# A change to a kernel

A Trainium2 kernel in Tile for eight cores. Each change is traced through the code before it is run; then its result is given, and at the end why.

## The inputs

From the reference program:

~~~python
kernel_name = 'mk_adj_resnorm_d4_adj_r2_9e31ba'
~~~

The reference program's inputs, by name, type and shape, before any split over the cores:

~~~text
x: bfloat16 [4096, 64]
adj: bfloat16 [4096, 4096]
L0_gnn_W: bfloat16 [64, 64]
L0_gnn_b: bfloat16 [64]
L1_gnn_W: bfloat16 [64, 64]
L1_gnn_att_self: bfloat16 [8, 8]
L1_gnn_att_neigh: bfloat16 [8, 8]
L1_gnn_bias: bfloat16 [8, 8]
L2_gnn_weight: bfloat16 [4, 64, 64]
~~~

## The kernel

This version passes the check below.

~~~python
from concourse import mybir, bass
BF = mybir.dt.bfloat16
F32 = mybir.dt.float32
AF = mybir.ActivationFunctionType
ALU = mybir.AluOpType
AX = mybir.AxisListType
ET = mybir.EngineType
CORES = [list(range(8))]
RCL = 1.0e13
N_ACT, N_POOL = 100, 40
EVACS = {2 * k + 1: (3 + (k + 1) // 2, (k + 1) % 2) for k in range(9)}
DMA_JT = [jt for jt in range(3, 32) if jt % 4 != 1]
FILL_AHEAD, ADD_AHEAD = 7, 4
EARLY = {jt: 1 for jt in DMA_JT if jt < 8}
BIG = 1.0e30
def input_shard_spec():
    return {"x": (("core_a", "core_b", "hbm"), None)}
def plan_units():
    plan, a_done, p_done = [], 0, 0
    for jt in range(32):
        a_want = 4 if jt < 4 or jt > 30 else 16 + (N_ACT - 20) * (jt - 3) / 27 - a_done
        n_act = max(0, min(4, round(a_want)))
        a_done += n_act
        p_want = N_POOL * min(1.0, (jt + 1.5) / 28) - p_done
        n_pool = max(0, min(4, round(p_want))) if jt < 29 else 0
        p1 = min(n_pool, 4 - n_act)
        p0 = 0 if jt in DMA_JT else n_pool - p1
        p_done += p0 + p1
        plan.append((n_act, p0, p1))
    return plan
def kernel(tc, ins, outs):
    nc = tc.nc
    x, adj, out = ins["x"], ins["adj"], outs[0]
    V, S, G, T, SP = nc.vector, nc.scalar, nc.gpsimd, nc.tensor, nc.sync
    with tc.sbuf_pool(name="big", bufs=1) as big, tc.sbuf_pool(name="small", bufs=1) as sm, \
         tc.psum_pool(name="pa", bufs=1) as psa, tc.psum_pool(name="pb", bufs=5) as psb, \
         tc.manual_schedule(engines={ET.PE, ET.DVE, ET.Activation, ET.Pool, ET.SP}):
        wf_cm = tc.sbuf_pool(name="wf", bufs=1)
        wfp = wf_cm.__enter__()
        acp_cm = tc.sbuf_pool(name="acp", bufs=1)
        acp = acp_cm.__enter__()
        S.preload_act_table_set("natural_log_exp_and_others")
        a_n = [big.tile([128, 4, 512], BF, name=f"a_n{R}") for R in range(8)]
        at = [big.tile([128, 4, 512], BF, name=f"at{R}") for R in range(8)]
        ac = [acp.tile([128, 4, 512], BF, name=f"ac{R}") for R in range(8)]
        pid = SP.partition_id()
        adjc = adj[:, bass.ds(pid * 512, 512)].rearrange("(r p t) j -> p r t j", p=128, t=4)
        adjr = adj[bass.ds(pid * 512, 512), :].rearrange("(p t) j -> p t j", t=4)
        xb0 = sm.tile([128, 4, 64], BF, name="xb0")
        S.dma_start(out=xb0[:], in_=x[:, :].rearrange("(p t) f -> p t f", t=4))
        w0 = sm.tile([64, 64], BF, name="w0")
        S.dma_start(out=w0[:], in_=ins["L0_gnn_W"][:, :])
        w1 = sm.tile([64, 80], BF, name="w1")
        S.dma_start(out=w1[:, 0:64], in_=ins["L1_gnn_W"][:, :])
        for R in range(8):
            SP.dma_start(out=ac[R][:], in_=adjc[:, R, :, :])
        for R in range(2):
            SP.dma_start(out=a_n[R][:], in_=adjr[:, :, R * 512:(R + 1) * 512])
        asn = sm.tile([64, 2], BF, name="asn")
        G.dma_start(out=asn[:, 0:1], in_=ins["L1_gnn_att_self"][:, :].rearrange("h d -> (h d)").unsqueeze(1))
        G.dma_start(out=asn[:, 1:2], in_=ins["L1_gnn_att_neigh"][:, :].rearrange("h d -> (h d)").unsqueeze(1))
        b0 = sm.tile([128, 64], BF, name="b0")
        G.dma_start(out=b0[:], in_=ins["L0_gnn_b"][:].unsqueeze(0).to_broadcast((128, 64)))
        b1 = sm.tile([1, 64], BF, name="b1")
        G.dma_start(out=b1[:], in_=ins["L1_gnn_bias"][:, :].rearrange("h d -> (h d)").unsqueeze(0))
        w2 = sm.tile([128, 4, 64], BF, name="w2")
        for half in range(2):
            G.dma_start(out=w2[64 * half:64 * half + 64, :, :], in_=ins["L2_gnn_weight"][:, :, :].rearrange("k i o -> i k o"))
        ident = sm.tile([128, 128], BF, name="ident")
        V.memset(ident[:], 1.0)
        hm = sm.tile([64, 8], F32, name="hm")
        V.memset(hm[:], 1.0)
        G.affine_select(out=ident[:], in_=ident[:], pattern=[[-1, 128]], compare_op=ALU.is_equal, fill=0.0, base=0, channel_multiplier=1)
        G.affine_select(out=hm[:], in_=hm[:], pattern=[[-8, 8]], compare_op=ALU.is_ge, fill=0.0, base=0, channel_multiplier=1)
        G.affine_select(out=hm[:], in_=hm[:], pattern=[[8, 8]], compare_op=ALU.is_ge, fill=0.0, base=7, channel_multiplier=-1)
        eps = sm.tile([128, 1], F32, name="eps")
        V.memset(eps[:], 1e-5)
        nbig = sm.tile([128, 1], F32, name="nbig")
        V.memset(nbig[:], -BIG)
        ones = sm.tile([128, 128], BF, name="ones")
        V.memset(ones[:], 1.0)
        zeros = sm.tile([128, 512], BF, name="zeros")
        V.memset(zeros[:], 0.0)
        sel = sm.tile([128, 4, 9], BF, name="sel")
        V.tensor_copy(out=sel[:], in_=ident[:].rearrange("p (q e) -> p q e", q=4)[:, :, 0:9])
        xwf = sm.tile([128, 4, 64], F32, name="xwf")
        xg = [[sm.tile([128, 8, 2, 64], BF, name=f"xg{i}{hf}") for hf in range(2)] for i in range(3)]
        xo = sm.tile([128, 8, 4, 64], BF, name="xo")
        gth = sm.tile([128, 8, 4, 8], BF, name="gth")
        gv = sm.tile([128, 8, 4, 144], BF, name="gv")
        def half(tl, hf):
            return tl[:, 2 * hf:2 * hf + 2, :]
        pools = [sm]
        def small(name, shape, dt=F32):
            return pools[-1].tile(shape, dt, name=name)
        wcount = [0]
        def warm(n):
            if n <= 0:
                return
            wcount[0] += 1
            pw = psb.tile([128, 512], F32, name="pt")
            for _ in range(n):
                T.matmul(pw[:], lhsT=ident[:], rhs=zeros[:], start=True, stop=True)
        def ln_stats(xin, st, mv):
            for t in range(4):
                V.bn_stats(out=st[:, t, :], in_=xin[:, t, :])
            for t in range(4):
                V.bn_aggr(out=mv[:, t, :], in_=st[:, t, :])
        def ln_rstd(mv, rs):
            S.activation(out=rs[:], in_=mv[:, :, 1], func=AF.Ln, bias=eps[:])
            S.activation(out=rs[:], in_=rs[:], func=AF.Exp, scale=-0.5)
        def ln_apply(xin, mean, rs, o, hf):
            for t in (2 * hf, 2 * hf + 1):
                V.tensor_scalar(out=o[:, t, :], in0=xin[:, t, :], scalar1=mean(t), scalar2=rs[:, t:t + 1], op0=ALU.subtract, op1=ALU.mult)
        shared = [gth[:], gv[:], xo[:]] + [g[:] for pair in xg for g in pair]
        with tc.collective(replica_groups=CORES, shared_outs=shared, sems=14) as cc:
            sems = list(cc.sems)
            def ag(o, i):
                s = sems.pop()
                inc = cc.remote_dma_broadcast_einops(o, i, remote_sem=s, repeat="R P T F -> S P R T F")
                cc.wait_inc(s, inc, acquire=[o])
            pwt = psa.tile([64, 64], BF, name="b0")
            T.transpose(pwt[:], w1[:, 0:64], ident[0:64, 0:64])
            wt = small("wt", [64, 64], BF)
            V.tensor_copy(out=wt[:], in_=pwt[:])
            pxt = psa.tile([64, 512], BF, name="b0")
            for t in range(4):
                T.transpose(pxt[:, t * 128:(t + 1) * 128], xb0[:, t, :], ident[:])
            xt0 = small("xt0", [64, 512], BF)
            V.tensor_copy(out=xt0[:], in_=pxt[:])
            pxw = psa.tile([128, 4, 64], F32, name="b1")
            for t in range(4):
                T.matmul(pxw[:, t, :], lhsT=xt0[:, t * 128:(t + 1) * 128], rhs=w0[:], start=True, stop=True)
            V.tensor_copy(out=xwf[:], in_=pxw[:])
            asel = small("asel", [64, 16], BF)
            V.tensor_tensor(out=asel[:, 0:8], in0=hm[:], in1=asn[:, 0:1].to_broadcast((64, 8)), op=ALU.mult)
            V.tensor_tensor(out=asel[:, 8:16], in0=hm[:], in1=asn[:, 1:2].to_broadcast((64, 8)), op=ALU.mult)
            pwa = psa.tile([64, 16], F32, name="b1")
            T.matmul(pwa[:], lhsT=wt[:], rhs=asel[:], start=True, stop=True)
            V.tensor_copy(out=w1[:, 64:80], in_=pwa[:])
            wrep = small("wrep", [64, 8, 128], BF)
            V.tensor_copy(out=wrep[:], in_=w1[:, 64:72].unsqueeze(2).to_broadcast((64, 8, 128)))
            b1x = small("b1x", [1, 4, 80], BF)
            V.memset(b1x[:], 0.0)
            V.tensor_copy(out=b1x[:, :, 0:64], in_=b1[:].unsqueeze(1).to_broadcast((1, 4, 64)))
            wc01 = small("wc01", [128, 64], BF)
            V.tensor_copy(out=wc01[0:64, :], in_=w2[0:64, 0, :])
            V.tensor_tensor(out=wc01[64:128, :], in0=w2[64:128, 1, :], in1=w2[64:128, 3, :], op=ALU.subtract)
            wc3 = small("wc3", [128, 64], BF)
            V.tensor_scalar(out=wc3[:], in0=w2[:, 3, :], scalar1=2.0, scalar2=None, op0=ALU.mult)
            pdeg = psa.tile([128, 4], F32, name="b2")
            T.matmul(pdeg[:], lhsT=ident[:], rhs=zeros[:, 0:4], start=True, stop=False, skip_group_check=True)
            for R in range(8):
                for u in range(4):
                    for t in range(4):
                        T.matmul(pdeg[:, t:t + 1], lhsT=ac[R][:, u, t::4], rhs=ones[:, 0:1], start=False, stop=R == 7 and u == 3, skip_group_check=True)
            deg = small("deg", [128, 4])
            msk = small("msk", [128, 4])
            dinv = small("dinv", [128, 4])
            zb = small("zb", [128, 4, 64], BF)
            V.tensor_scalar(out=deg[:], in0=pdeg[:], scalar1=1.0, scalar2=1e-18, op0=ALU.add, op1=ALU.max)
            V.tensor_scalar(out=msk[:], in0=pdeg[:], scalar1=-1.0, scalar2=None, op0=ALU.is_gt)
            S.activation(out=deg[:], in_=deg[:], func=AF.Ln)
            S.activation(out=deg[:], in_=deg[:], func=AF.Exp, scale=-0.5)
            V.tensor_tensor(out=xwf[:], in0=xwf[:], in1=msk[:].unsqueeze(2).to_broadcast((128, 4, 64)), op=ALU.mult)
            for hf in range(2):
                V.tensor_tensor(out=half(zb, hf), in0=half(xwf, hf), in1=deg[:, 2 * hf:2 * hf + 2].unsqueeze(2).to_broadcast((128, 2, 64)), op=ALU.mult)
                ag(xg[0][hf][:], half(zb, hf))
            V.tensor_tensor(out=dinv[:], in0=deg[:], in1=msk[:], op=ALU.mult)
            V.tensor_copy(out=a_n[2][:, 0, 0:1], in_=zb[:, 2, 0:1])
            for R in range(2, 8):
                SP.dma_start(out=a_n[R][:], in_=adjr[:, :, R * 512:(R + 1) * 512])
            def transposes(R, engs):
                for h2 in range(2):
                    pt = psb.tile([128, 2, 512], BF, name="pt")
                    for u in range(2):
                        for t in range(4):
                            T.transpose(pt[:, u, t * 128:(t + 1) * 128], a_n[R][:, t, 2 * h2 + u::4], ident[:])
                    if engs[h2] == "v":
                        V.tensor_copy(out=at[R][:, 2 * h2:2 * h2 + 2, :], in_=pt[:])
                    else:
                        S.copy(out=at[R][:, 2 * h2:2 * h2 + 2, :], in_=pt[:])
            for R in range(2):
                transposes(R, "va")
            wtiles = {}
            def new_fill(jt):
                wtiles[jt, 0] = wfp.tile([128, 4, 512], BF, name="wf", bufs=9)
                return wtiles[jt, 0]
            def minus_big(eng, jt, w, q):
                if eng is V:
                    V.tensor_scalar(out=w[:, q, :], in0=at[jt // 4][:, jt % 4, :], scalar1=1.0, scalar2=BIG, op0=ALU.subtract, op1=ALU.mult)
                else:
                    S.activation(out=w[:, q, :], in_=at[jt // 4][:, jt % 4, :], func=AF.Identity, scale=BIG, bias=nbig[:])
            for jt, by_act in EARLY.items():
                w = new_fill(jt)
                for q in range(4):
                    minus_big(S if q < by_act else V, jt, w, q)
            psum0 = [psa.tile([128, 2, 64], F32, name=f"b{1 + k}") for k in range(2)]
            for k in range(2):
                T.matmul(psum0[k][:].rearrange("p t f -> p (t f)"), lhsT=ident[:], rhs=half(zb, k).rearrange("p t f -> p (t f)"), start=True, stop=False, skip_group_check=True)
            for hf in range(2):
                for t in range(4):
                    for R in range(8):
                        for u in range(2):
                            T.matmul(psum0[t // 2][:, t % 2, :], lhsT=ac[R][:, 2 * hf + u, t::4], rhs=xg[0][hf][:, R, u, :], start=False, stop=hf == 1 and R == 7 and u == 1, skip_group_check=True)
            acp_cm.__exit__(None, None, None)
            h0 = small("h0", [128, 4, 64])
            x1b = small("x1b", [128, 4, 64], BF)
            x1f = small("x1f", [128, 4, 64])
            st0, mv0, rs0 = small("st0", [128, 4, 6]), small("mv0", [128, 4, 2]), small("rs0", [128, 4])
            def tr_half(R, h2, eng):
                pt = psb.tile([128, 2, 512], BF, name="pt")
                for u in range(2):
                    for t in range(4):
                        T.transpose(pt[:, u, t * 128:(t + 1) * 128], a_n[R][:, t, 2 * h2 + u::4], ident[:])
                (V.tensor_copy if eng == "v" else S.copy)(out=at[R][:, 2 * h2:2 * h2 + 2, :], in_=pt[:])
            for hf in range(2):
                V.tensor_tensor(out=half(h0, hf), in0=psum0[hf][:], in1=dinv[:, 2 * hf:2 * hf + 2].unsqueeze(2).to_broadcast((128, 2, 64)), op=ALU.mult)
                if hf:
                    V.bn_aggr(out=mv0[:, 0, :], in_=st0[:, 0, :])
                V.tensor_tensor(out=half(h0, hf), in0=half(h0, hf), in1=b0[:].unsqueeze(1).to_broadcast((128, 2, 64)), op=ALU.add)
                if hf:
                    V.bn_aggr(out=mv0[:, 1, :], in_=st0[:, 1, :])
                V.scalar_tensor_tensor(out=half(h0, hf), in0=half(h0, hf), scalar=0.0, in1=half(xb0, hf), op0=ALU.max, op1=ALU.add)
                for t in (2 * hf, 2 * hf + 1):
                    V.bn_stats(out=st0[:, t, :], in_=h0[:, t, :])
            for t in (2, 3):
                V.bn_aggr(out=mv0[:, t, :], in_=st0[:, t, :])
            tr_half(2, 0, "a")
            ln_rstd(mv0, rs0)
            tr_half(2, 1, "a")
            tr_half(3, 0, "a")
            acc = [psa.tile([128, 512], F32, name=("b0", "b1")[g]) for g in range(2)]
            for g in range(2):
                T.matmul(acc[g][:], lhsT=ident[:], rhs=zeros[:], start=True, stop=False, skip_group_check=True)
            po = psa.tile([128, 4, 72], F32, name="b2")
            T.matmul(po[:].rearrange("p t f -> p (t f)"), lhsT=ident[:], rhs=zeros[:, 0:288], start=True, stop=False, skip_group_check=True)
            pxt1 = psb.tile([64, 512], BF, name="pt")
            xt1 = small("xt1", [64, 512], BF)
            pf = psb.tile([128, 4, 80], F32, name="pt")
            T.matmul(pf[:].rearrange("p t f -> p (t f)"), lhsT=ones[0:1, :], rhs=b1x[:].rearrange("p t f -> p (t f)"), start=True, stop=False, skip_group_check=True)
            for hf in range(2):
                ln_apply(h0, lambda t: mv0[:, t, 0:1], rs0, x1b, hf)
                for t in (2 * hf, 2 * hf + 1):
                    T.transpose(pxt1[:, t * 128:(t + 1) * 128], x1b[:, t, :], ident[:])
            for hf in range(2):
                V.tensor_copy(out=xt1[:, 256 * hf:256 * hf + 256], in_=pxt1[:, 256 * hf:256 * hf + 256])
                for t in (2 * hf, 2 * hf + 1):
                    T.matmul(pf[:, t, :], lhsT=xt1[:, t * 128:(t + 1) * 128], rhs=w1[:], start=False, stop=True, skip_group_check=True)
            beta, rr, thf = small("beta", [128, 4, 8]), small("rr", [128, 4, 8]), small("thf", [128, 4, 8])
            payt = small("payt", [128, 4, 8], BF)
            payv = small("payv", [128, 4, 144], BF)
            S.activation(out=thf[:], in_=pf[:, :, 72:80], func=AF.Exp, scale=-0.8)
            S.activation(out=beta[:], in_=pf[:, :, 72:80], func=AF.Exp)
            S.activation(out=rr[:], in_=pf[:, :, 64:72], func=AF.Exp, scale=0.8)
            V.tensor_scalar(out=payt[:], in0=thf[:], scalar1=-1.0, scalar2=None, op0=ALU.mult)
            ag(gth[:], payt[:])
            diag = small("diag", [128, 4, 4, 128], BF)
            def make_diag(k):
                if k >= 2:
                    G.tensor_tensor(out=diag[:, :, k, :], in0=ident[:].unsqueeze(1).to_broadcast((128, 4, 128)), in1=rr[:, :, 4 + k:5 + k].to_broadcast((128, 4, 128)), op=ALU.mult)
                    return
                for t in range(4):
                    V.tensor_scalar(out=diag[:, t, k, :], in0=ident[:], scalar1=rr[:, t, 4 + k:5 + k], scalar2=None, op0=ALU.mult)
            rb = [sm.tile([128, 4, 512], BF, name=f"rb{g}") for g in range(2)]
            def rb_pe(g, q):
                pr = psb.tile([128, 512], F32, name="pt")
                T.matmul(pr[:], lhsT=wrep[:, 4 * g + q, :], rhs=xt1[:], start=True, stop=True)
                S.activation(out=rb[g][:, q, :], in_=pr[:], func=AF.Exp, scale=0.8)
            def rb_clamp(g):
                V.tensor_scalar(out=rb[g][:], in0=rb[g][:], scalar1=RCL, scalar2=1.0 / RCL, op0=ALU.min, op1=ALU.max)
            for q in range(4):
                rb_pe(0, q)
            for q in range(4):
                rb_pe(1, q)
            payV = payv[:, :, 0:72].rearrange("p t (h e) -> p t h e", e=9)
            payD = payv[:, :, 72:144].rearrange("p t (h e) -> p t h e", e=9)
            fv = pf[:, :, 0:64].rearrange("p t (h d) -> p t h d", d=8)
            V.tensor_tensor(out=payV[:, :, :, 0:8], in0=fv, in1=beta[:].unsqueeze(3).to_broadcast((128, 4, 8, 8)), op=ALU.mult)
            V.tensor_copy(out=payV[:, :, :, 8], in_=beta[:])
            V.tensor_scalar(out=rr[:], in0=rr[:], scalar1=RCL, scalar2=1.0 / RCL, op0=ALU.min, op1=ALU.max)
            make_diag(0)
            make_diag(1)
            G.tensor_tensor(out=payD, in0=payV, in1=thf[:].unsqueeze(3).to_broadcast((128, 4, 8, 9)), op=ALU.mult)
            ag(gv[:], payv[:])
            make_diag(2)
            make_diag(3)
            rb_clamp(0)
            wk_cm = tc.sbuf_pool(name="work", bufs=1)
            wk = wk_cm.__enter__()
            gthv = gth[:].rearrange("p r t h -> p (r t) h")
            def dve_ts(jt, g, qs):
                w = wtiles[jt, g]
                for q in qs:
                    src = w if g == 0 and jt in DMA_JT else rb[g]
                    V.tensor_scalar(out=w[:, q, :], in0=src[:, q, :], scalar1=gthv[:, jt, 4 * g + q:4 * g + q + 1], scalar2=0.0, op0=ALU.add, op1=ALU.max)
            def mask(jt, g, npool, n):
                w = wtiles[jt, g]
                a = at[jt // 4][:, jt % 4, :].unsqueeze(1)
                if npool:
                    G.tensor_tensor(out=w[:, 0:npool, :], in0=w[:, 0:npool, :], in1=a.to_broadcast((128, npool, 512)), op=ALU.mult)
                if n > npool:
                    V.tensor_tensor(out=w[:, npool:n, :], in0=w[:, npool:n, :], in1=a.to_broadcast((128, n - npool, 512)), op=ALU.mult)
            def act_unit(jt, k):
                pd = psb.tile([128, 512], F32, name="pt")
                for t in range(4):
                    T.matmul(pd[:, t * 128:(t + 1) * 128], lhsT=a_n[jt // 4][:, t, jt % 4::4], rhs=diag[:, t, k, :], start=True, stop=True)
                S.activation(out=wtiles[jt, 1][:, k, :], in_=pd[:], func=AF.Relu, bias=gthv[:, jt, 4 + k:5 + k])
            def final(jt, g):
                w = wtiles[jt, g]
                for q in range(4):
                    h = 4 * g + q
                    T.matmul(acc[g][32 * q:32 * q + 9, :], lhsT=gv[:, jt // 4, jt % 4, 9 * h:9 * h + 9], rhs=w[:, q, :], start=False, stop=False, skip_group_check=True, tile_position=(0, 32 * q))
            def delta(jt):
                for t in range(4):
                    T.matmul(po[:, t, :], lhsT=at[jt // 4][:, jt % 4, t * 128:(t + 1) * 128], rhs=gv[:, jt // 4, jt % 4, 72:144], start=False, stop=False, skip_group_check=True)
            def fill(jt):
                w = new_fill(jt)
                minus_big(V, jt, w, 0)
                SP.dma_start(out=w[:, 1:4, :], in_=w[:, 0:1, :].to_broadcast((128, 3, 512)))
            def add(jt):
                G.dma_start(out=wtiles[jt, 0][:], in_=rb[0][:], accum_op=ALU.add)
            plan = plan_units()
            todo, ready, deltas = [], [], list(range(32))
            for jt in range(FILL_AHEAD):
                if jt in DMA_JT and jt not in EARLY:
                    fill(jt)
            for jt in range(ADD_AHEAD):
                if jt in DMA_JT:
                    add(jt)
            for jt in range(32):
                n_act, p0, p1 = plan[jt]
                if jt + ADD_AHEAD in DMA_JT:
                    add(jt + ADD_AHEAD)
                ev = None
                if jt in EVACS:
                    R, h2 = EVACS[jt]
                    ev = psb.tile([128, 2, 512], BF, name="pt")
                    for u in range(2):
                        for t in range(4):
                            T.transpose(ev[:, u, t * 128:(t + 1) * 128], a_n[R][:, t, 2 * h2 + u::4], ident[:])
                for g in range(2):
                    if (jt, g) not in wtiles:
                        wtiles[jt, g] = wk.tile([128, 4, 512], BF, name=f"w{g}", bufs=4 + 2 * g)
                for k in range(4 - n_act, 4):
                    act_unit(jt, k)
                dma = jt in DMA_JT
                new = [] if dma else [(jt, 0, p0, 4)]
                if jt + FILL_AHEAD in DMA_JT and jt + FILL_AHEAD not in EARLY:
                    fill(jt + FILL_AHEAD)
                dve_ts(jt, 0, range(4))
                if jt == 0:
                    rb_clamp(1)
                if dma:
                    ready.append((jt, 0))
                if n_act < 4:
                    dve_ts(jt, 1, range(4 - n_act))
                    new.append((jt, 1, p1, 4 - n_act))
                else:
                    ready.append((jt, 1))
                if ev is not None:
                    V.tensor_copy(out=at[R][:, 2 * h2:2 * h2 + 2, :], in_=ev[:])
                for args in todo:
                    mask(*args)
                    ready.append(args[:2])
                todo = new
                if jt % 2 == 1:
                    while ready and ready[0][0] <= jt - (3 if jt < 31 else 2):
                        final(*ready.pop(0))
                    while deltas and deltas[0] <= (jt - 1 if jt < 27 else jt + 2):
                        delta(deltas.pop(0))
            for t in range(4):
                G.tensor_scalar(out=x1f[:, t, :], in0=h0[:, t, :], scalar1=mv0[:, t, 0:1], scalar2=rs0[:, t:t + 1], op0=ALU.subtract, op1=ALU.mult)
            for args in todo:
                mask(*args)
                ready.append(args[:2])
            for d in deltas:
                delta(d)
            for args in ready:
                final(*args)
            wk_cm.__exit__(None, None, None)
            wf_cm.__exit__(None, None, None)
            tail_cm = tc.sbuf_pool(name="tail", bufs=1)
            pools.append(tail_cm.__enter__())
            accs = [[small(f"accs{g}{hf}", [128, 256], BF) for hf in range(2)] for g in range(2)]
            h1 = small("h1", [128, 4, 64])
            x2f, x2b = small("x2f", [128, 4, 64]), small("x2b", [128, 4, 64], BF)
            st1, mv1, rs1 = small("st1", [128, 4, 6]), small("mv1", [128, 4, 2]), small("rs1", [128, 4])
            rden = small("rden", [128, 4, 8])
            for hf in range(2):
                (V.tensor_copy if hf == 0 else S.copy)(out=accs[0][hf][:], in_=acc[0][:, 256 * hf:256 * hf + 256])
            for hf in range(2):
                (V.tensor_copy if hf == 0 else S.copy)(out=accs[1][hf][:], in_=acc[1][:, 256 * hf:256 * hf + 256])
            for hf in range(2):
                for t in range(2):
                    for g in range(2):
                        T.matmul(po[:, 2 * hf + t, 36 * g:36 * g + 36], lhsT=accs[g][hf][:, t * 128:(t + 1) * 128], rhs=sel[:].rearrange("p q e -> p (q e)"), start=False, stop=True, skip_group_check=True)
            warm(12)
            for k in range(3):
                for hf in range(2):
                    ts = slice(2 * hf, 2 * hf + 2)
                    pov = po[:, ts, :].rearrange("p t (h e) -> p t h e", e=9)
                    if k == 0:
                        V.reciprocal(out=rden[:, ts, :], in_=pov[:, :, :, 8])
                    elif k == 1:
                        V.tensor_tensor(out=half(h1, hf).rearrange("p t (h d) -> p t h d", d=8), in0=pov[:, :, :, 0:8], in1=rden[:, ts, :].unsqueeze(3).to_broadcast((128, 2, 8, 8)), op=ALU.mult)
                    else:
                        V.scalar_tensor_tensor(out=half(h1, hf), in0=half(h1, hf), scalar=0.0, in1=half(x1f, hf), op0=ALU.max, op1=ALU.add)
            ln_stats(h1, st1, mv1)
            ln_rstd(mv1, rs1)
            for hf in range(2):
                ln_apply(h1, lambda t: mv1[:, t, 0:1], rs1, x2b, hf)
                ag(xg[1][hf][:], half(x2b, hf))
            def spmm(src, names=("pt", "pt")):
                pa = [(psb if n == "pt" else psa).tile([128, 2, 64], F32, name=n) for n in names]
                for k in range(2):
                    T.matmul(pa[k][:].rearrange("p t f -> p (t f)"), lhsT=ident[:], rhs=zeros[:, 0:128], start=True, stop=False, skip_group_check=True)
                for hf in range(2):
                    for t in range(4):
                        for R in range(8):
                            for u in range(2):
                                T.matmul(pa[t // 2][:, t % 2, :], lhsT=at[R][:, 2 * hf + u, t * 128:(t + 1) * 128], rhs=src[hf][:, R, u, :], start=False, stop=hf == 1 and R == 7 and u == 1, skip_group_check=True)
                return pa
            pout = [psa.tile([128, 2, 64], F32, name=f"b{k}") for k in range(2)]
            for k in range(2):
                T.matmul(pout[k][:].rearrange("p t f -> p (t f)"), lhsT=ident[:], rhs=zeros[:, 0:128], start=True, stop=False, skip_group_check=True)
            for hf in range(2):
                ln_apply(h1, lambda t: mv1[:, t, 0:1], rs1, x2f, hf)
            c01 = small("c01", [128, 4, 128], BF)
            V.tensor_copy(out=c01[:, :, 0:64], in_=x2b[:])
            pa = spmm(xg[1])
            t1b = small("t1b", [128, 4, 64], BF)
            for hf in range(2):
                V.tensor_copy(out=half(t1b, hf), in_=pa[hf][:])
                ag(xg[2][hf][:], half(t1b, hf))
            V.tensor_copy(out=c01[:, :, 64:128], in_=t1b[:])
            pc = psb.tile([128, 512], BF, name="pt")
            for t in range(4):
                T.transpose(pc[:, t * 128:(t + 1) * 128], c01[:, t, :], ident[:])
            c01t = small("c01t", [128, 512], BF)
            S.copy(out=c01t[:], in_=pc[:])
            pa = spmm(xg[2])
            t2b = small("t2b", [128, 4, 64], BF)
            for hf in range(2):
                V.scalar_tensor_tensor(out=half(t2b, hf), in0=pa[hf][:], scalar=2.0, in1=half(x2f, hf), op0=ALU.mult, op1=ALU.subtract)
                ag(xg[0][hf][:], half(t2b, hf))
            for t in range(4):
                T.matmul(pout[t // 2][:, t % 2, :], lhsT=c01t[:, t * 128:(t + 1) * 128], rhs=wc01[:], start=False, stop=False, skip_group_check=True)
            pc2 = psb.tile([64, 512], BF, name="pt")
            for t in range(4):
                T.transpose(pc2[:, t * 128:(t + 1) * 128], t2b[:, t, :], ident[:])
            t2t = small("t2t", [64, 512], BF)
            S.copy(out=t2t[:], in_=pc2[:])
            for t in range(4):
                T.matmul(pout[t // 2][:, t % 2, :], lhsT=t2t[:, t * 128:(t + 1) * 128], rhs=w2[0:64, 2, :], start=False, stop=False, skip_group_check=True)
            pT = [psb.tile([128, 256], F32, name="pt") for k in range(2)]
            for hf in range(2):
                for k in range(2):
                    for R in range(8):
                        for u in range(2):
                            T.matmul(pT[k][64 * u:64 * u + 64, :], lhsT=xg[0][hf][:, R, u, :], rhs=at[R][:, 2 * hf + u, 256 * k:256 * k + 256], start=hf == 0 and R == 0, stop=hf == 1 and R == 7)
            t3t = [small(f"t3t{k}", [128, 256], BF) for k in range(2)]
            V.tensor_copy(out=t3t[0][:], in_=pT[0][:])
            S.copy(out=t3t[1][:], in_=pT[1][:])
            for t in range(4):
                T.matmul(pout[t // 2][:, t % 2, :], lhsT=t3t[t // 2][:, (t % 2) * 128:(t % 2 + 1) * 128], rhs=wc3[:], start=False, stop=True, skip_group_check=True)
            warm(14)
            h2, x3f, x3b = small("h2", [128, 4, 64]), small("x3f", [128, 4, 64]), small("x3b", [128, 4, 64], BF)
            st2, mv2, rs2 = small("st2", [128, 4, 6]), small("mv2", [128, 4, 2]), small("rs2", [128, 4])
            for hf in range(2):
                V.tensor_tensor(out=half(h2, hf), in0=pout[hf][:], in1=half(x2f, hf), op=ALU.add)
                for t in (2 * hf, 2 * hf + 1):
                    V.bn_stats(out=st2[:, t, :], in_=h2[:, t, :])
                for t in (2 * hf, 2 * hf + 1):
                    V.bn_aggr(out=mv2[:, t, :], in_=st2[:, t, :])
            ln_rstd(mv2, rs2)
            for hf in range(2):
                ln_apply(h2, lambda t: mv2[:, t, 0:1], rs2, x3b, hf)
                ag(xg[1][hf][:], half(x3b, hf))
            for hf in range(2):
                ln_apply(h2, lambda t: mv2[:, t, 0:1], rs2, x3f, hf)
            y = small("y", [128, 4, 64])
            V.tensor_scalar(out=y[:], in0=x3f[:], scalar1=0.9, scalar2=1.0, op0=ALU.mult, op1=ALU.add)
            st3, mv3, rs3 = small("st3", [128, 4, 6]), small("mv3", [128, 4, 2]), small("rs3", [128, 4])
            ln_stats(y, st3, mv3)
            ln_rstd(mv3, rs3)
            pa = spmm(xg[1])
            pr = small("pr", [128, 4, 64])
            outer, mean = small("outer", [128, 4]), small("mean", [128, 4])
            ob = small("ob", [128, 4, 64], BF)
            for hf in range(2):
                ts = slice(2 * hf, 2 * hf + 2)
                for t in (2 * hf, 2 * hf + 1):
                    V.tensor_tensor_reduce(out=pr[:, t, :], in0=pa[hf][:, t % 2, :], in1=x3f[:, t, :], scale=1.0, scalar=0.0, op0=ALU.mult, op1=ALU.add, accum_out=outer[:, t:t + 1])
                V.scalar_tensor_tensor(out=mean[:, ts], in0=outer[:, ts], scalar=-0.01, in1=mv3[:, ts, 0], op0=ALU.mult, op1=ALU.add)
                V.scalar_tensor_tensor(out=mean[:, ts], in0=outer[:, ts], scalar=0.01, in1=mean[:, ts], op0=ALU.mult, op1=ALU.add)
                ln_apply(y, lambda t: mean[:, t:t + 1], rs3, ob, hf)
                ag(xo[:, :, ts, :], half(ob, hf))
        SP.dma_start(out=out[:, :].rearrange("(r p t) f -> p r (t f)", p=128, t=4), in_=xo[:].rearrange("p r t f -> p r (t f)"))
        tail_cm.__exit__(None, None, None)
~~~

## The check

Each version is built for the chip and then run in the instruction-level simulator with its race detector on. The run must end, and the outputs must be finite and agree with the reference within bounds. A version can fail by a data race, a semaphore race, a deadlock, NaN or inf, wrong values, a read of memory that it has not written, or a refusal by the build. The simulator fills memory that was never written with NaN and refuses most reads of bytes that still belong to an earlier tile. Tile gives a tile its slot at its first write; tiles of one tag take their slots in the order in which the code first writes them, while other ready work may be reordered; a deadlock over slots is found when the kernel is built. The race detector takes semaphore waits and drains, with what follows from them, as order. Queue order serves between TensorE's matmuls and transposes, except in the row-tile case below; on another engine it does not order a compute instruction's write after an earlier compute instruction's read, whatever the distance. It also counts as data races, when nothing orders them, two engines on one PSUM bank and 32-partition quadrant, reads included; two matmuls from different row tiles of one tiling mode into one bank and quadrant; and two Pool instructions in which different Q7 cores both read or both write the same 16 partitions, the cores being counted from each operand's start partition. A wait on an engine's compute instruction covers its earlier compute instructions. Most reads of SBUF or PSUM bytes last written under another tensor's name are refused, padding included.

## Change 1, to the kernel above

~~~diff
--- before.py
+++ after.py
@@ -13,6 +13,7 @@
 FILL_AHEAD, ADD_AHEAD = 7, 4
 EARLY = {jt: 1 for jt in DMA_JT if jt < 8}
 BIG = 1.0e30
+N_SAFE = 30.0
 def input_shard_spec():
     return {"x": (("core_a", "core_b", "hbm"), None)}
 def plan_units():
@@ -87,7 +88,7 @@
         xg = [[sm.tile([128, 8, 2, 64], BF, name=f"xg{i}{hf}") for hf in range(2)] for i in range(3)]
         xo = sm.tile([128, 8, 4, 64], BF, name="xo")
         gth = sm.tile([128, 8, 4, 8], BF, name="gth")
-        gv = sm.tile([128, 8, 4, 144], BF, name="gv")
+        gv = sm.tile([128, 8, 4, 145], BF, name="gv")
         def half(tl, hf):
             return tl[:, 2 * hf:2 * hf + 2, :]
         pools = [sm]
@@ -113,7 +114,7 @@
             for t in (2 * hf, 2 * hf + 1):
                 V.tensor_scalar(out=o[:, t, :], in0=xin[:, t, :], scalar1=mean(t), scalar2=rs[:, t:t + 1], op0=ALU.subtract, op1=ALU.mult)
         shared = [gth[:], gv[:], xo[:]] + [g[:] for pair in xg for g in pair]
-        with tc.collective(replica_groups=CORES, shared_outs=shared, sems=14) as cc:
+        with tc.collective(replica_groups=CORES, shared_outs=shared, sems=15) as cc:
             sems = list(cc.sems)
             def ag(o, i):
                 s = sems.pop()
@@ -249,7 +250,8 @@
                     T.matmul(pf[:, t, :], lhsT=xt1[:, t * 128:(t + 1) * 128], rhs=w1[:], start=False, stop=True, skip_group_check=True)
             beta, rr, thf = small("beta", [128, 4, 8]), small("rr", [128, 4, 8]), small("thf", [128, 4, 8])
             payt = small("payt", [128, 4, 8], BF)
-            payv = small("payv", [128, 4, 144], BF)
+            payv = small("payv", [128, 4, 145], BF)
+            ag(xo[:], x1b[:])
             S.activation(out=thf[:], in_=pf[:, :, 72:80], func=AF.Exp, scale=-0.8)
             S.activation(out=beta[:], in_=pf[:, :, 72:80], func=AF.Exp)
             S.activation(out=rr[:], in_=pf[:, :, 64:72], func=AF.Exp, scale=0.8)
@@ -281,6 +283,10 @@
             V.tensor_scalar(out=rr[:], in0=rr[:], scalar1=RCL, scalar2=1.0 / RCL, op0=ALU.min, op1=ALU.max)
             make_diag(0)
             make_diag(1)
+            big_n, flag = small("big_n", [128, 4, 8]), small("flag", [1, 1], mybir.dt.int32)
+            flag_p = small("flag_p", [128, 1], BF)
+            S.activation(out=big_n[:], in_=pf[:, :, 72:80], func=AF.Square)
+            V.tensor_reduce(out=payv[:, :, 144], in_=big_n[:], axis=AX.X, op=ALU.max)
             G.tensor_tensor(out=payD, in0=payV, in1=thf[:].unsqueeze(3).to_broadcast((128, 4, 8, 9)), op=ALU.mult)
             ag(gv[:], payv[:])
             make_diag(2)
@@ -320,6 +326,73 @@
                 SP.dma_start(out=w[:, 1:4, :], in_=w[:, 0:1, :].to_broadcast((128, 3, 512)))
             def add(jt):
                 G.dma_start(out=wtiles[jt, 0][:], in_=rb[0][:], accum_op=ALU.add)
+            def exact_attention():
+                with tc.sbuf_pool(name="exact", bufs=1) as ex:
+                    w1n = ex.tile([64, 8, 128], BF, name="w1n")
+                    V.tensor_copy(out=w1n[:], in_=w1[:, 72:80].unsqueeze(2).to_broadcast((64, 8, 128)))
+                    xat = ex.tile([64, 8, 512], BF, name="xat")
+                    fj, nj = ex.tile([128, 8, 4, 8, 9], BF, name="fj"), ex.tile([128, 8, 4, 8], F32, name="nj")
+                    V.memset(fj[:], 1.0)
+                    bias = b1x[:].rearrange("p t f -> p (t f)")
+                    def project(lhs):
+                        pn = psb.tile([128, 4, 80], F32, name="pt")
+                        T.matmul(pn[:].rearrange("p t f -> p (t f)"), lhsT=ones[0:1, :], rhs=bias, start=True, stop=False, skip_group_check=True)
+                        for t in range(4):
+                            T.matmul(pn[:, t, :], lhsT=lhs[:, t * 128:(t + 1) * 128], rhs=w1[:], start=False, stop=True, skip_group_check=True)
+                        return pn
+                    for R in range(8):
+                        px = psb.tile([64, 512], BF, name="pt")
+                        for t in range(4):
+                            T.transpose(px[:, t * 128:(t + 1) * 128], xo[:, R, t, :], ident[:])
+                        V.tensor_copy(out=xat[:, R, :], in_=px[:])
+                        pn = project(xat[:, R, :])
+                        for t in range(4):
+                            V.tensor_copy(out=fj[:, R, t, :, 0:8], in_=pn[:, t, 0:64].rearrange("p (h d) -> p h d", d=8))
+                        V.tensor_copy(out=nj[:, R, :, :], in_=pn[:, :, 72:80])
+                    own = ex.tile([128, 4, 8], F32, name="own")
+                    V.tensor_copy(out=own[:], in_=project(xt1)[:, :, 64:72])
+                    mx = ex.tile([128, 4, 8, 8], F32, name="mx")
+                    nrep = ex.tile([128, 8, 512], F32, name="nrep")
+                    neg = ex.tile([128, 4, 512], F32, name="neg")
+                    val = ex.tile([128, 512], F32, name="val")
+                    for R in range(8):
+                        for h in range(8):
+                            pr = psb.tile([128, 512], F32, name="pt")
+                            T.matmul(pr[:], lhsT=w1n[:, h, :], rhs=xat[:, R, :], start=True, stop=True)
+                            S.copy(out=nrep[:, h, :], in_=pr[:])
+                        V.tensor_scalar(out=neg[:].rearrange("p t (u c) -> p t u c", u=4), in0=a_n[R][:].rearrange("p t (c u) -> p t u c", u=4), scalar1=1.0, scalar2=1.0e10, op0=ALU.subtract, op1=ALU.mult)
+                        for t in range(4):
+                            for h in range(8):
+                                V.tensor_tensor(out=val[:], in0=nrep[:, h, :], in1=neg[:, t, :], op=ALU.add)
+                                V.tensor_reduce(out=mx[:, t, h, R:R + 1], in_=val[:], axis=AX.X, op=ALU.max)
+                    m = ex.tile([128, 4, 8], F32, name="m")
+                    V.tensor_reduce(out=m[:], in_=mx[:], axis=AX.X, op=ALU.max)
+                    V.tensor_tensor(out=m[:], in0=m[:], in1=own[:], op=ALU.add)
+                    V.scalar_tensor_tensor(out=m[:], in0=m[:], scalar=0.2, in1=m[:], op0=ALU.mult, op1=ALU.max)
+                    srep, mrep = nrep, ex.tile([128, 8, 512], F32, name="mrep")
+                    dm = ex.tile([128, 128], BF, name="dm")
+                    for h in range(8):
+                        pr = psb.tile([128, 512], F32, name="pt")
+                        T.matmul(pr[:], lhsT=wrep[:, h, :], rhs=xt1[:], start=True, stop=True)
+                        S.copy(out=srep[:, h, :], in_=pr[:])
+                        pm = psb.tile([128, 512], F32, name="pt")
+                        for t in range(4):
+                            V.tensor_scalar(out=dm[:], in0=ident[:], scalar1=m[:, t, h:h + 1], scalar2=None, op0=ALU.mult)
+                            T.matmul(pm[:, t * 128:(t + 1) * 128], lhsT=ones[:], rhs=dm[:], start=True, stop=True)
+                        S.copy(out=mrep[:, h, :], in_=pm[:])
+                    wx = ex.tile([128, 512], BF, name="wx")
+                    T.matmul(po[:].rearrange("p t f -> p (t f)"), lhsT=ident[:], rhs=zeros[:, 0:288], start=True, stop=False, skip_group_check=True)
+                    for R in range(8):
+                        V.tensor_scalar(out=neg[:], in0=at[R][:], scalar1=1.0, scalar2=1.0e10, op0=ALU.subtract, op1=ALU.mult)
+                        for u in range(4):
+                            for h in range(8):
+                                V.tensor_scalar(out=val[:], in0=srep[:, h, :], scalar1=nj[:, R, u, h:h + 1], scalar2=None, op0=ALU.add)
+                                V.scalar_tensor_tensor(out=val[:], in0=val[:], scalar=0.2, in1=val[:], op0=ALU.mult, op1=ALU.max)
+                                V.tensor_tensor(out=val[:], in0=val[:], in1=mrep[:, h, :], op=ALU.subtract)
+                                V.tensor_tensor(out=val[:], in0=val[:], in1=neg[:, u, :], op=ALU.add)
+                                S.activation(out=wx[:], in_=val[:], func=AF.Exp)
+                                for t in range(4):
+                                    T.matmul(po[:, t, 9 * h:9 * h + 9], lhsT=wx[:, t * 128:(t + 1) * 128], rhs=fj[:, R, u, h, :], start=False, stop=R == 7 and u == 3, skip_group_check=True)
             plan = plan_units()
             todo, ready, deltas = [], [], list(range(32))
             for jt in range(FILL_AHEAD):
@@ -351,6 +424,12 @@
                 dve_ts(jt, 0, range(4))
                 if jt == 0:
                     rb_clamp(1)
+                if jt == 14:
+                    V.tensor_reduce(out=flag_p[:], in_=gv[:, :, :, 144], axis=AX.XY, op=ALU.max)
+                    V.tensor_scalar(out=flag_p[:], in0=flag_p[:], scalar1=N_SAFE * N_SAFE, scalar2=None, op0=ALU.is_gt)
+                    pfl = psb.tile([1, 1], F32, name="pt")
+                    T.matmul(pfl[:], lhsT=flag_p[:], rhs=ones[:, 0:1], start=True, stop=True)
+                    V.tensor_scalar(out=flag[:], in0=pfl[:], scalar1=0.0, scalar2=None, op0=ALU.is_gt)
                 if dma:
                     ready.append((jt, 0))
                 if n_act < 4:
@@ -395,6 +474,9 @@
                 for t in range(2):
                     for g in range(2):
                         T.matmul(po[:, 2 * hf + t, 36 * g:36 * g + 36], lhsT=accs[g][hf][:, t * 128:(t + 1) * 128], rhs=sel[:].rearrange("p q e -> p (q e)"), start=False, stop=True, skip_group_check=True)
+            unsafe = nc.values_load(flag[0:1, 0:1], engines=[ET.PE, ET.DVE, ET.Activation, ET.Pool], min_val=0, max_val=1)
+            with tc.If(unsafe > 0):
+                exact_attention()
             warm(12)
             for k in range(3):
                 for hf in range(2):
~~~

### Trace

1. The hunks, in order.
   - `N_SAFE = 30.0`: a constant.
   - `gv` grows from 144 to 145 columns (9216 to 9280 bytes per partition).
   - `sems=15` replaces 14.
   - `payv` becomes 145 wide, and `ag(xo[:], x1b[:])` is added before the gth gather.
   - `big_n`, `flag` and `flag_p` are new in `sm`. An ACT Square reads `pf`, and a DVE reduce writes `payv[:, :, 144]`.
   - `exact_attention` is defined: pool `exact`, psb tag `pt`, `po`, and reads of `xo`.
   - At jt 14: two DVE operations, a [1,1] matmul in a `pt` slot, and a DVE write of `flag`.
   - After the last `po` matmuls: `nc.values_load` on four engines and `tc.If(unsafe > 0)`.

2. Semaphore count. The `ag` calls are xg0 ×2, gth, gv, xg1 ×2, xg2 ×2, xg0 ×2, xg1 ×2 and xo ×2, which is 14. The added `xo` gather makes 15. `sems.pop()` takes each once, so index 0 is popped by the last `xo` half and the list is never empty. Closed by `sems=15`.

3. Shapes of the gathers. `x1b` is [128,4,64] and `xo` is [128,8,4,64], which fits `"R P T F -> S P R T F"`. `payv` [128,4,145] goes to `gv` [128,8,4,145], 1160 contiguous bytes per rank. Old readers index `9 * h:9 * h + 9` (at most 72) and `72:144`, so column 144 is outside them.

4. Is every byte of `payv` written before it is sent? payV columns 0–71 come from two DVE writes (e 0–7 and e 8), payD 72–143 from Pool, and column 144 from `V.tensor_reduce(out=payv[:, :, 144], ...)` for all four t. `ag(gv[:], payv[:])` follows all of them. `x1b` is filled by both `ln_apply` halves before its gather. Nothing is unwritten.

5. Legality of the flag producers. ACT may read PSUM, and `big_n` is fp32 in SBUF. The reduction is a max into bf16, not a sum, so rounding does not accumulate. `gv[:, :, :, 144]` has free dims 8 and 4, reduced over XY to [128,1]. The matmul takes lhsT [128,1] and rhs [128,1] in bf16 and gives [1,1] fp32. DVE compares it to 0 and writes int32 0 or 1 to SBUF. Each DVE operation has at most one PSUM input. Closed on the operands.

6. Lifetime of `pf`. Its first write, the bias matmul, precedes the first transpose into `pxt1`. Then eight `rb_pe` tiles use tag `pt` with five slots. The new Square is on ACT after all eight Exp calls of `rb_pe`, and it now holds `pf` until then. Can that starve the slots? `pf` keeps one of five. `pxt1` ends after its two DVE copies, and each `pr` ends after its Exp. With slots given from the free ones, the fourth `pr` takes `pxt1`'s slot or an earlier `pr`'s slot, and so on to the eighth.
   With a strict ring of five the order would be pf 0, pxt1 1, pr 2, 3, 4, then 0 again. The fourth `pr` would wait for `pf`, whose Square stands behind that tile's own Exp on ACT, which is a cycle. Slot allocation draws from a free pool, so the ring reading is not the expected one. The step leaves a residue of risk but not a failure.

7. The jt 14 block. jt 14 is even and not in `EVACS`, so no `ev` tile is held. `pfl` is first written after the act units of jt 14, whose `pd` tiles are released by ACT Relu. Those Relu writes need w1 slots. At jt 13 the finals had run for the `w1` entries with jt at most 9, so a slot of the six is free. PE waits for `flag_p` from DVE, and DVE then waits for PE. DVE reaches `flag_p` after `dve_ts(14, 0, ...)`, which needs no later PE work. No cycle. The in-place read-after-write on `flag_p` is the case for which the Trainium skill's VectorE page demands a semaphore; Tile supplies it.

8. Space, before the loop ends. `big` is 65536. `sm` adds up to about 53120 with the new tiles (xg 12288, gv 9280, rb 8192, xo 4096, diag 4096 among them). wf is 36864, and wk is 4·4096 + 6·4096 = 40960. The total is about 196480 against roughly 212992. In the tail, wf and wk are gone and `exact` needs 2048 + 8192 + 4608 + 1024 + 128 + 1024 + 16384 + 8192 + 2048 + 128 + 16384 + 256 + 1024 = 61440, less than the 77824 freed. It fits.

9. The branch condition. `flag` is written once by DVE, and `values_load` reads it on PE, DVE, ACT and Pool. The body uses PE, DVE and ACT only, with no DMA, so leaving SP out strands nothing. Every core gathers the same `gv`, so all cores decide alike. With layer-normalised `x1b`, |n| over 30 is unlikely for ordinary weights, so the branch is likely not taken and `po` keeps its old result. The drawn inputs are not printed in full.

10. Would the body be right if taken or merely built? `project` needs 320 fp32, one bank. `w1n` [64,128] by `xat` [64,512] gives one bank. `neg` reorders `a_n` columns 4c+u into u·128+c, which matches `xat` columns t·128+p. `po` is restarted by a zero matmul with `start=True` over all 288 columns, and later matmuls add. `fj` column 8 keeps the memset 1.0, the denominator. Views have at most three free dims, apart from the contiguous `fj[:]` of the memset. No illegal operand is seen.

11. `xo` is now written twice. Can a late `ag(xo[:, :, ts, :], ...)` from core B meet core C still reading the early copy, or B's own early write? B's late send depends on the final `spmm(xg[1])`, which needs C's second xg1 send. C computes that after its `tc.If`, so C's reads of `xo` are past.
   For the two writes, C's early `cc.wait_inc(s, inc, acquire=[o])` stands in code before its later sends. Where that wait is placed is not printed. If it is a queue instruction, as written, C's later sends follow it. With the branch not taken there is no reader of the early copy, so this order rests on the wait itself. No printed line shows it absent.

12. Tail tiles after the `If` do not reuse bytes of `exact`: `tail` is opened before it and stays open. The pool closes inside the body, and each of c01, t1b and the like is written before it is read. Tile generates the waits for both paths. `warm(12)` only writes its own psb tile.

13. Square needs an activation table. The compiler adds loads for a function not in the active set, and cheap functions are filler in the sets. At worst this costs time.

14. Weighing. No certain fault was found. The riskiest new access is the early `xo` gather with no reader on the untaken path, closed by `cc.wait_inc(s, inc, acquire=[o])` and by the xg1 exchange before the late write. Second is the longer hold of `pf`, closed by free-pool slots; on a strict ring it would be a build deadlock. The forecast is a pass, with deadlock as the main alternative.

Verdict before the run: it passes the check (chance of passing: 66 in 100).

### Result

The version failed with a data race.

~~~text
concourse.bass_interp.WorkerRaceCondition: Worker process crashed during simulation: 1 (exit code 1), 2 (exit code 1), 3 (exit code 1), 4 (exit code 1), 5 (exit code 1), 6 (exit code 1), 7 (exit code 1), 8 (exit code 1)
Worker 1 raised bass_rust.RaceCondition: Multi-core race on xo_191: prior op issued by core 6, current op issued by core 6 (detected on core 0)
WRITE(xo_191) without proper synchronization with prior op WRITE(xo_191) that updates collective_12_88 to 10, but this WRITE only waited on collective_12_88 >= 0.
Prior Instruction I-657 :  PL RemoteDMABroadcastHostgenTriggerAnt wait:S[DVE_88]>=58 out=[dt.bfloat16@xo_191_set:[[2048, 128], [1, 2048]]] in=[dt.bfloat16@x1b_577_set:[[256, 128], [1, 256]]] contiguous_bytes=512 remote_sem=113 remote_sem_name=collective_12_88 local_sem_update=SyncUpdate(sync_type='semaphore', id=139, ant_name='DMAHOSTGEN3_88', update_mode='sem-add-imm', update_value=16, update_reg=None) src_stride_d=0 src_stride_i=262144 src_stride_j=0 dst_stride_s=512 dst_stride_i=262144 dst_stride_j=0 dim_i=128 dim_j=1 dst_shared=False cce=0 cce_dtype=0 replica_group_size=8 port_peer_only=Fa [cut]
Current Instruction I-6080 :  PL RemoteDMABroadcastHostgenTriggerAnt wait:S[DVE_88]>=1976 out=[dt.bfloat16@xo_191_set:[[2048, 128], [256, 8], [1, 128]]] in=[dt.bfloat16@ob_6073_set:[[256, 128], [1, 128]]] contiguous_bytes=256 remote_sem=102 remote_sem_name=collective_1_88 local_sem_update=SyncUpdate(sync_type='semaphore', id=138, ant_name='DMAHOSTGEN2_88', update_mode='sem-add-imm', update_value=16, update_reg=None) src_stride_d=0 src_stride_i=262144 src_stride_j=0 dst_stride_s=512 dst_stride_i=262144 dst_stride_j=0 dim_i=128 dim_j=1 dst_shared=False cce=0 cce_dtype=0 replica_group_size=8 port [cut]
Prior Instruction Traceback:
File "kernel.py", line 254, in kernel
ag(xo[:], x1b[:])
File "kernel.py", line 121, in ag
inc = cc.remote_dma_broadcast_einops(o, i, remote_sem=s, repeat="R P T F -> S P R T F")
~~~

## Trying a fix

Both writes reach core 0 from core 6: I-657 is the added `ag(xo[:], x1b[:])`, I-6080 the first late half `ag(xo[:, :, ts, :], half(ob, hf))`. Fifteen slots are popped from index 14, so the early send has `collective_12`, raised to 10 by the fifth push of 2, and I-6080 has `collective_1`. `cc.wait_inc` executes nothing here; later local accesses of `xo` wait, and its early readers stand in `exact_attention`. Without that arm, core 0 does not wait for the early 16 before its last `xg1` sends, so core 6 learns nothing of it; the zero matches. The other printed waits are on `DVE_88`; both instructions are cut. A repair needs receipt reported to each sender, or separate bytes. A separate destination suffices. `xg[0]` and `xg[1]`, also reused, have unconditional readers in between.

~~~diff
--- before.py
+++ after.py
@@ -88,4 +88,5 @@
         xg = [[sm.tile([128, 8, 2, 64], BF, name=f"xg{i}{hf}") for hf in range(2)] for i in range(3)]
         xo = sm.tile([128, 8, 4, 64], BF, name="xo")
+        xe = sm.tile([128, 8, 4, 64], BF, name="xe")
         gth = sm.tile([128, 8, 4, 8], BF, name="gth")
         gv = sm.tile([128, 8, 4, 145], BF, name="gv")
@@ -114,5 +115,5 @@
             for t in (2 * hf, 2 * hf + 1):
                 V.tensor_scalar(out=o[:, t, :], in0=xin[:, t, :], scalar1=mean(t), scalar2=rs[:, t:t + 1], op0=ALU.subtract, op1=ALU.mult)
-        shared = [gth[:], gv[:], xo[:]] + [g[:] for pair in xg for g in pair]
+        shared = [gth[:], gv[:], xo[:], xe[:]] + [g[:] for pair in xg for g in pair]
         with tc.collective(replica_groups=CORES, shared_outs=shared, sems=15) as cc:
             sems = list(cc.sems)
@@ -252,5 +253,5 @@
             payt = small("payt", [128, 4, 8], BF)
             payv = small("payv", [128, 4, 145], BF)
-            ag(xo[:], x1b[:])
+            ag(xe[:], x1b[:])
             S.activation(out=thf[:], in_=pf[:, :, 72:80], func=AF.Exp, scale=-0.8)
             S.activation(out=beta[:], in_=pf[:, :, 72:80], func=AF.Exp)
@@ -344,5 +345,5 @@
                         px = psb.tile([64, 512], BF, name="pt")
                         for t in range(4):
-                            T.transpose(px[:, t * 128:(t + 1) * 128], xo[:, R, t, :], ident[:])
+                            T.transpose(px[:, t * 128:(t + 1) * 128], xe[:, R, t, :], ident[:])
                         V.tensor_copy(out=xat[:, R, :], in_=px[:])
                         pn = project(xat[:, R, :])
~~~

The early gather lands in `xe`, written once and read only in the arm, while `xo` again receives just its two disjoint late halves. The count stays at fifteen gathers, and the early one is waited for at the end of the kernel. `xe` adds 4096 bytes, for about 200576 of about 212,800 in the loop. The failing run got past the build, so slots are unlikely to fail. The remaining risk is another fault behind this one around the conditional body. Chance of passing: 85 in 100.

The patched version passed the check.

The run confirms that separate bytes for the early gather remove the race; the patched version was not run on a chip. The patch cures the fault and adds no wait. It gives up 4096 bytes per partition in `sm` and no part of the change. The arm stays untaken, since the flag's lines are unchanged, so the pass says nothing of the arithmetic in `exact_attention` or of its reads of `xe`.

## Why change 1 failed

The deciding rule comes from the tools' source: by default `cc.wait_inc` only declares a count, and later local uses of the acquired buffer wait for it. Two pushes into the same bytes therefore need a wait for the first on the receiver, such as that of such a use or a blocking wait (`block_collective=True`), followed by a message to the second sender. Before the change `xo` needed neither: it received two disjoint halves, each once, and its local reader was the output DMA.

On a chip a whole attention phase separates the two sends, nothing printed shows harm, and only the checker objects.

The trace in hindsight. Step 11 picked the right pair and closed it wrongly. It wrote "If it is a queue instruction, as written, C's later sends follow it" and "No printed line shows it absent". By default the call executes nothing, and step 11 itself noted that the untaken path has no reader. The xg1 exchange it cited shows that C's reads are over, not that an early write has landed on C. Those are different facts, and the second is the one that orders two writes.

Step 14 repeats the wait and the xg1 exchange as what closes the access. Step 9's expectation that the branch is not taken agrees with the message and should have led to this fault.

Step 6's strict-ring deadlock did not appear: the failing version and the patched version were both built with the same `pf` hold. Step 8's 61440 recounts correctly but leaves out the `tail` pool, which is open at the branch and takes about 15 KiB.

To carry over. When the same bytes of a gathered buffer are sent into twice, find on every executed path something, such as a local read or write or a blocking wait, that waits for the first count and comes before a message on which the second send depends; a reader inside an untaken `tc.If` arm does not serve. Where a path has none, add one or give the first send its own buffer.
